# A change to a kernel

A Trainium2 kernel in raw Bass. Each change is traced through the code before it is run; then its result is given, and at the end why.

## The inputs

From the reference program:

~~~python
kernel_name = 'mk_cond_resid_d1_seqx_r2_4b7b71'
_drawn_inputs = setup_inputs
def setup_inputs(seed: int=0):
    np.random.seed(seed)
    _w = jnp.asarray
    def _rec_inputs():
        import jax
        import jax.numpy as jnp
        _rk = jax.random.key(seed)
        x = -0.000125 + 0.9999 * jax.random.normal(jax.random.fold_in(_rk, 1), (16, 512, 512), jnp.float32)
        _lenS = 512 - jax.random.randint(jax.random.fold_in(_rk, 7), (16,), 0, max(1, 512 // 4) + 1, jnp.int32)
        _lenS2 = 512 - jax.random.randint(jax.random.fold_in(_rk, 8), (16,), 0, max(1, 512 // 4) + 1, jnp.int32)
        itok_B_0_7 = jax.random.randint(jax.random.fold_in(_rk, 11), (16,), 0, 8, jnp.int32)
        return (x, itok_B_0_7)
    x, itok_B_0_7 = _rec_inputs()
    def _L0_cond_setup():
        import jax, jax.numpy as jnp
        import numpy as np
        IN, HID, OUT, PART, E = (512, 2048, 512, 128, 8)
        B, N = (16, 1024)
        key = jax.random.key(seed)
        ks = jax.random.split(key, 8)
        s1 = 1.0 / np.sqrt(IN)
        s2 = 1.0 / np.sqrt(HID)
        return {'x': jax.random.normal(ks[0], (B, N, IN), dtype=jnp.float32), 'indices': jax.random.randint(ks[1], (B,), 0, E, dtype=jnp.int64), 'W1': jax.random.uniform(ks[2], (IN, HID), jnp.float32, -s1, s1), 'b1': jax.random.uniform(ks[3], (HID,), jnp.float32, -s1, s1), 'W2': jax.random.uniform(ks[4], (HID, OUT - PART), jnp.float32, -s2, s2), 'b2': jax.random.uniform(ks[5], (OUT - PART,), jnp.float32, -s2, s2), 'We': jax.random.uniform(ks[6], (E, HID, PART), jnp.float32, -s2, s2), 'be': jax.random.uniform(ks[7], (E, PART), jnp.float32, -s2, s2)}
    _L0_cond_all = _L0_cond_setup()
    _L0_cond_in = {k: v for k, v in _L0_cond_all.items() if k in ('W1', 'b1', 'W2', 'b2', 'We', 'be')}
    del _L0_cond_all
    return {'x': x, 'itok_B_0_7': itok_B_0_7, 'L0_cond_W1': _L0_cond_in['W1'], 'L0_cond_b1': _L0_cond_in['b1'], 'L0_cond_W2': _L0_cond_in['W2'], 'L0_cond_b2': _L0_cond_in['b2'], 'L0_cond_We': _L0_cond_in['We'], 'L0_cond_be': _L0_cond_in['be']}
def setup_inputs(seed=0):
    import zlib
    import numpy as np
    out = dict(_drawn_inputs(seed))
    spreads = {}
    factors = {'L0_cond_b1': 6.363, 'L0_cond_b2': 4.872, 'L0_cond_be': 8.0}
    for name, (base, spread) in spreads.items():
        noise = np.random.default_rng([zlib.crc32(name.encode()), seed]).standard_normal(out[name].shape)
        drawn = base * np.exp(spread * noise) if base else spread * noise
        out[name] = jnp.asarray(drawn.astype(out[name].dtype))
    for name, factor in factors.items():
        out[name] = (out[name] * factor).astype(out[name].dtype)
    return out
~~~

## The kernel

This version passes the check below. Parts that the changes do not touch are left out, as marked.

~~~python
from contextlib import ExitStack
import concourse.bass as bass
from concourse import mybir
P = 128
B, N, IN, HID, OUT = 16, 512, 512, 2048, 512
PART, E = 128, 8
SHARED = OUT - PART
NH = N // 2
KC = IN // P
KH = KC // 2
HT = HID // P
OT = OUT // P
ST = SHARED // P
D = 4
C = HT // D
# ... lines 16 to 18 left out
PLAIN = 2
# ... lines 20 to 56 left out
def build(nc, x, idx, w1, w1f, w2, w2p, w2o, we, b1, b2, be, out):
    with ExitStack() as ctx:
        def sb(name, shape, dt):
            return ctx.enter_context(nc.sbuf_tensor(name, shape, dt))
        def sem(name):
            return ctx.enter_context(nc.semaphore(name))
# ... lines 63 to 69 left out
        w2_sums = sb("w2_sums", [P, 2, D, 4, 2, P], F16)
# ... lines 71 to 88 left out
        all_e_max = sb("all_e_max", [P, E], BF16)
# ... lines 90 to 102 left out
        e_scale = sb("e_scale", [P, 1], F32)
        out_inv = sb("out_inv", [P, 2], F32)
        scale = sb("scale", [P, 2, 2], F32)
        inv = sb("inv", [P, 2, 2], F32)
        undo1 = sb("undo1", [P, 2, D], F32)
        undo2 = sb("undo2", [P, 2, 2], F32)
        banks = ctx.enter_context(nc.psum_tensor("banks", [P, 2, 2, NH], F32))
        out_ps = ctx.enter_context(nc.psum_tensor("out_ps", [P, 2, N], F32))
        q_ps = ctx.enter_context(nc.psum_tensor("q_ps", [P, 4, 2, NH], F32))
        tops = q_ps[:, 3, 1]
        w1_tops, w2_tops, first_x_tops = tops[:, 0:D], tops[:, D:2 * D], tops[:, 2 * D:2 * D + KC]
        x_tops, e_tops, all_e_tops = tops[:, 12:14], tops[:, 14:15], tops[:, 16:16 + E]
        xy = out_ps[:, 1].rearrange("p (j n) -> p j n", j=2)
        late_x_tops = xy[:, 0, 0:2]
        heads = out_ps[:, 0].rearrange("p (j n) -> p j n", j=2)
        x_loaded = [sem("x_loaded_even"), sem("x_loaded_odd")]
        first_x_loaded = [sem(f"first_x_loaded{k}") for k in range(2)]
        w1_loaded = [sem(f"w1_loaded{d}") for d in range(D)]
        w1_rest_loaded = sem("w1_rest_loaded")
        w1_reloaded = sem("w1_reloaded")
        w2_reloaded = sem("w2_reloaded")
        w2_loaded = [sem(f"w2_loaded{d}") for d in range(D)]
# ... lines 125 to 131 stand in the diff
        ones_set = sem("ones_set")
        first_x_max_done = sem("first_x_max_done")
        first_x_all_done = sem("first_x_all_done")
        x_max_read = sem("x_max_read")
        x_max_done = sem("x_max_done")
        x_all_done = sem("x_all_done")
        w1_max_done = sem("w1_max_done")
        w1_all_done = sem("w1_all_done")
        w2_max_done = sem("w2_max_done")
        w2_all_done = sem("w2_all_done")
        e_max_done = sem("e_max_done")
        e_all_done = sem("e_all_done")
        all_e_max_done = sem("all_e_max_done")
        all_e_all_done = sem("all_e_all_done")
        all_e_step = sem("all_e_step")
        all_e_scaled = sem("all_e_scaled")
        first_step = sem("first_step")
        first_h_scaled = sem("first_h_scaled")
        x_step = sem("x_step")
        e_step = sem("e_step")
        x_scaled = sem("x_scaled")
        w1_scaled = sem("w1_scaled")
        w2_scaled = sem("w2_scaled")
        e_scaled = sem("e_scaled")
# ... lines 156 to 210 left out
        out_ready = [sem(f"out_ready{o}") for o in range(OT)]
        def place(r, part):
            return h_ring[:, r, part].rearrange("p a n -> p (a n)").bitcast(F32)
        def w1_raw(d):
            if d == 2:
                return x_raw[:, 1].rearrange("p k n -> p (k n)")
            if d == 3:
                return t_sum[:, :, :, :].rearrange("p a k n -> p (a k n)")
            return place(d, 1)
        s_sum = place(1, 1)
        w2_s_sum = t_sum[:, :, :, :].rearrange("p a k n -> p (a k n)").rearrange("p (g k n) -> p g k n", g=2, k=4)
        def w2_raw(d):
            if d < 2:
                raw = w2_sums[:, :, :, :, :, :].rearrange("p a d k j c -> p (a d k j c)").bitcast(F32)
                return raw[:, d * C * SHARED:(d + 1) * C * SHARED]
            return place(0, 1)[:, :C * SHARED] if d == 3 else kept[:, :, :, :].rearrange("p k j n -> p (k j n)")
        eh_raw = t_sum[:, :, :, :].rearrange("p a k n -> p (a k n)").rearrange("p (g k n) -> p g k n", g=2, k=4)
        es = e_raw[:, :, :].rearrange("p d n -> p (d n)").bitcast(F16).rearrange("p (a d n) -> p a d n", a=2, d=D)
        kept_xy = h_ring[:, :, :, :, :].rearrange("p r s a n -> p (r s a n)").bitcast(F32).rearrange(
            "p (q n) -> p q n", q=8)[:, :, 3 * NH:]
        KEPT_A, KEPT_B, KEPT_57 = slice(0, 2), slice(4, 6), slice(1, 5, 3)
        def s4_place(t, d, n):
# ... lines 233 to 238 stand in the diff
            if i in T_OF:
                return t_sum[:, T_OF[i]]
            return {P1: x_block(par, 0, 0), P2: x_block(par, 1, 0), P3: x_block(par, 1, 1)}[i]
        first_x = [t[:, :, :, :].rearrange("p i k n -> p (i k n)")[:, :KC * N].rearrange("p (k n) -> p k n", k=KC)
                   for t in (x_hi, x_lo)]
        def first_bank(n):
            if n % RING == 3:
                return out_ps[:, 0]
            bank = banks[:, n % RING] if n % RING < 2 else q_ps[:, 2]
            return bank.rearrange("p j n -> p (j n)")
        def flat(t, d, a, n):
            return t[:, d, a:a + n].rearrange("p a k j c -> p (a k j c)")
        def u_block(d, i, n):
            return u[:, d % 2, AT[i, n]]
        def u_flat(d):
            return u[:, d % 2].rearrange("p a j n -> p (a j n)")
        def u_tile(t, c):
            i, j = c // 2, c % 2
            a, z = AT[i, 0], AT[i, 1]
            return t[:, a:z + 1:z - a, j]
        def full(b):
            return not isinstance(b, int) or b >= FULL
        def first_full(b):
            return isinstance(b, int) and b == FULL
        def half_number(b, half):
            return 2 * (b - FULL) + half
        def plain(b):
            return isinstance(b, int) and b < PLAIN
        def group_free(engine, b, d):
            if d < D - 1:
                engine.wait_ge(l2_done, (D - 1) * b + d + 1)
            elif plain(b):
                engine.wait_ge(plain_summed, OT * b + OT)
            else:
                engine.wait_ge(q_summed, 4 * (b - PLAIN) + 4)
        def u_free(engine, b, d):
            if isinstance(b, int) and D * b + d - 2 < D * PLAIN:
                engine.wait_ge(h_lo_done, D * b + d - 1)
            else:
                engine.wait_ge(ht_lo_done, D * (b - PLAIN) + d - 1)
        def h_free(engine, b, d):
            if d >= 2:
                group_free(engine, b, d - 2)
            elif not (isinstance(b, int) and b == 0):
# ... lines 283 to 287 left out
        def _(sp):
# ... lines 289 to 295 left out
            def load_expert(b, par, after=None):
                e = sp.value_load(idx[0:1, bass.ds(b, 1)], min_val=0, max_val=E - 1)
                if after is not None:
                    sp.wait_ge(e_lo_done, after)
                sp.dma_start(e_raw[:, :, :].rearrange("p d n -> p (d n)"),
                             we[bass.ds(e, 1)].rearrange("a p n -> (a p) n")).then_inc(e_loaded, 16)
                sp.dma_start(be_sb[:, par:par + 1],
                             be[bass.ds(e, 1)].rearrange("a p n -> (a p) n")).then_inc(e_loaded, 16)
            def load_half(b, half, par=None):
                e = sp.value_load(idx[0:1, bass.ds(b, 1)], min_val=0, max_val=E - 1)
                if par is not None:
                    e_next = sp.value_load(idx[0:1, bass.ds(b + 1, 1)], min_val=0, max_val=E - 1)
# ... lines 308 to 314 left out
                sp.dma_start(eh_raw[:, :, 0:2].rearrange("p g k n -> p g (k n)"),
                             we[bass.ds(e, 1), :, v].rearrange("a p (g n) -> (a p) g n", g=2)).then_inc(eh_loaded, 16)
                if par is not None:
# ... lines 318 to 328 left out
            def reload_w1(d):
                if d > 0:
                    sp.wait_ge(s_lo_done, d)
                sp.dma_start(s_sum, w1[d]).then_inc(w1_reloaded, 16)
# ... lines 333 to 348 left out
                sp.dma_start(x_raw[:, 0, KH * k:KH * (k + 1)], x[0, :, KH * k:KH * (k + 1)]
                             ).then_inc(first_x_loaded[k], 16)
                sp.dma_start(w1_raw(0)[:, half * k:half * (k + 1)], w1f[:, half * k:half * (k + 1)]
                             ).then_inc(w1_rest_loaded if k else w1_loaded[0], 16)
            load_w1(1)
            sp.dma_start(b1_sb[:, :], b1).then_inc(b1_loaded, 16)
            load_w1(2)
            load_w1(3)
            load_w2(0)
            load_w2(1)
            load_w2(2)
            sp.wait_ge(w1_max_done, D)
            sp.wait_ge(first_l1_done, C)
            load_w2(3)
            load_expert(0, 0)
            sp.dma_start(b2_sb[:, :], b2).then_inc(b2_loaded, 16)
            sp.wait_ge(w1_lo_done, 3)
            for k in range(KC):
                load_x(1, 1, k)
            reload_w1(0)
            reload_w1(1)
            load_expert(1, 1, D)
            reload_w1(2)
# ... lines 372 to 380 stand in the diff
            load_expert(2, 0, 2 * D)
            reload_w2(0)
            reload_w2(1)
            store(1, 1, 0)
            store(1, 1, 1)
            reload_x(3, 1, 0)
            store(1, 1, 2)
            reload_x(3, 1, 1)
            store(1, 1, 3)
            reload_x(3, 1, 2)
            reload_x(3, 1, 3)
            e = sp.value_load(idx[0:1, FULL:FULL + 1], min_val=0, max_val=E - 1)
            sp.wait_ge(residual_done, FULL - 1)
            load_bias(e, 1)
            full_batch(3, 1)
            full_batch(4, 0)
            with sp.Fori(0, B // 2 - 3) as pair:
                full_batch(2 * pair + 5, 1)
                full_batch(2 * pair + 6, 0)
            full_batch(B - 1, 1, True)
            sp.wait_ge(q_mixed, 6 * (B - 1 - PLAIN) + 1)
            sp.dma_start(out[B - 1, 0, :, :NH], x_raw[:, 1, 0, :NH]).then_inc(out_stored[0], 16)
            for o in (1, 2, 3):
                store(B - 1, 1, o)
            sp.wait_ge(out_ready[0], B)
            sp.dma_start(out[B - 1, 0, :, NH:], x_raw[:, 1, 0, NH:]).then_inc(out_stored[0], 16)
            for o in range(OT):
                sp.wait_ge(out_stored[o], 16 * B if o > 0 else 16 * B + 16)
        @block.gpsimd
# ... lines 410 to 418 stand in the diff
                act.wait_ge(x_scaled, 1)
                nc.scalar.activation(first_x[0][:, k], x_raw[:, 0, k], ACT.Copy,
                                     scale=scale[:, 0, 0:1]).then_inc(first_x_hi, 1)
            def x_split(b, par, i):
                if i in T_OF:
                    act.wait_ge(t_added, 4 * (b - 1) + T_READY[i])
                if isinstance(b, int) and b == 1:
                    act.wait_ge(first_l1_done, HT)
                else:
                    act.wait_ge(l1_done, OPS * (strassen(b, 0) - 1) + i + 1)
                act.wait_ge(x_scaled, b + 1)
                nc.scalar.activation(x_hi[:, i], x_operand(par, i), ACT.Copy,
                                     scale=scale[:, par, 0:1]).then_inc(x_hi_done, 1)
            def w1_split(d, a=0, n=4):
                act.wait_ge(w1_scaled, d if d > 0 else D)
                if d == 0:
                    act.wait_ge(w1_reloaded, 16)
                raw = w1_raw(d) if d > 0 else s_sum
                nc.scalar.activation(flat(w1_hi, d, a, n), raw[:, a * BLOCK:(a + n) * BLOCK], ACT.Copy,
                                     scale=w1_scale[:, d:d + 1]).then_inc(w1_hi_done, 1)
            def s_split(d):
                act.wait_ge(s_added, 4 * d + 4)
                act.wait_ge(first_l1_done, C * d + C)
                nc.scalar.activation(flat(w1_hi, d, 3, 4), s_sum, ACT.Copy,
                                     scale=w1_scale[:, d:d + 1]).then_inc(s_hi_done, 1)
            def h_split(b, par, d):
                if isinstance(b, int) and b == 0:
                    act.wait_ge(first_h_scaled, 1)
                    act.wait_ge(first_gelu_done, C * d + C)
                else:
                    act.wait_ge(gelu_done, strassen(b, d) + 1)
                h_free(act, b, d)
                n = 3 * N if full(b) else C * N
                nc.scalar.activation(h_ring[:, d % 2, 0, 0, :n], u_flat(d)[:, :n], ACT.Copy,
                                     scale=scale[:, par, 1:2]).then_inc(h_hi_done, 1)
            def ht_split(b, par, d):
                if plain(b):
# ... lines 456 to 469 stand in the diff
            def q_keep(b, par):
                if plain(b):
                    return
                act.wait_ge(q_summed, 4 * (b - PLAIN) + 1)
                if not (isinstance(b, int) and b == PLAIN):
                    act.wait_ge(out_ready[1], b)
                nc.scalar.activation(u_mix[:, :], q_ps[:, 0, 0], ACT.Copy, scale=undo2[:, par, 0:1]).then_inc(q_kept, 1)
            def w2_split(d):
                act.wait_ge(w2_scaled, 1)
                nc.scalar.activation(w2_hi[:, d].rearrange("p c n -> p (c n)"), w2_raw(d), ACT.Copy,
                                     scale=w2_scale[:, :]).then_inc(w2_hi_done, 1)
            def e_split(b, d):
                act.wait_ge(e_scaled, b + 1)
                if not (isinstance(b, int) and b == 0):
                    if d < D - 1 or plain(b - 1):
                        group_free(act, b - 1, d)
                    else:
                        act.wait_ge(o_summed, 2 * (b - 1 - PLAIN) + 2)
                nc.scalar.activation(e_hi[:, d].rearrange("p c n -> p (c n)"), e_raw[:, d], ACT.Copy,
                                     scale=e_scale[:, :]).then_inc(e_hi_done, 1)
            def eh_split(b, half):
                act.wait_ge(eh_loaded, 32 * half_number(b, half) + 32)
                if first_full(b):
                    act.wait_ge(all_e_scaled, 1)
# ... lines 494 to 497 left out
            def s1_split(half):
                act.wait_ge(es_added, 4 * half + 1)
                for g in range(2):
                    done = nc.scalar.activation(s1_place(w2_hi, 2 * half + g, 1)[:, 0],
                                                eh_raw[:, g, 3].rearrange("p (j n) -> p j n", j=2), ACT.Copy,
                                                scale=w2_scale[:, :])
                done.then_inc(s1_hi_done, 1)
            def es_split(b, half):
                n = half_number(b, half)
                act.wait_ge(es_added, 4 * n + 3)
                if first_full(b) and half == 0:
# ... lines 509 to 518 left out
            def xy_keep(b, par, late):
                k = b - FULL
                act.wait_ge(xy_summed, 4 * k + (2 if late else 1))
                if not first_full(b):
# ... lines 523 to 526 left out
            def residual(b, par):
                if isinstance(b, int) and b == 0:
# ... lines 529 to 532 left out
                if full(b):
# ... lines 534 to 540 left out
            def keep(b, d, k):
                s = strassen(b, d)
                first = isinstance(b, int) and s == 0
# ... lines 544 to 556 left out
            def gelus(b, par, d):
                s = strassen(b, d)
                un = undo1[:, par, d:d + 1]
                act.wait_ge(c22_added, s + 1)
                for j in range(2):
                    t = u_block(d, 1, 1)[:, j]
                    nc.scalar.activation(t, t, ACT.Gelu, scale=un, bias=b1_sb[:, C * d + 2 + j:C * d + 3 + j])
                act.wait_ge(l1_done, OPS * s + P4 + 1)
                u_free(act, b, d)
                for j in range(2):
                    done = nc.scalar.activation(u_block(d, 1, 0)[:, j], banks[:, BANK_A, j], ACT.Gelu, scale=un,
                                                bias=b1_sb[:, C * d + 2 + j:C * d + 3 + j])
                done.then_inc(c21_read, 1)
            def last_gelus(b, par, d):
                s = strassen(b, d)
                un = undo1[:, par, d:d + 1]
                act.wait_ge(c12_added, s + 1)
                for j in range(2):
                    t = u_tile(u[:, d % 2], j)
                    done = nc.scalar.activation(t, t, ACT.Gelu, scale=un,
                                                bias=b1_sb[:, C * d + j:C * d + j + 1])
                done.then_inc(gelu_done, 1)
            def full_batch(b, par, last=False):
                for i in (P4,) if first_full(b) else (P5, P7, P4):
                    x_split(b, par, i)
                keep(b, 0, 0)
                h_split(b - 1, 1 - par, 3)
                x_split(b, par, P3)
                keep(b, 0, 1)
# ... lines 586 to 596 stand in the diff
                keep(b, 1, 1)
                residual(b, par)
                keep(b, 1, 2)
                ht_split(b, par, 0)
                gelus(b, par, 1)
                last_gelus(b, par, 1)
                keep(b, 2, 0)
                h_split(b, par, 1)
                eh_split(b, 1)
# ... lines 606 to 615 stand in the diff
                es_split(b, 1)
                keep(b, 3, 1)
                xy_keep(b, par, True)
                keep(b, 3, 2)
                ht_split(b, par, 2)
                gelus(b, par, 3)
                if not last:
                    x_split(b + 1, 1 - par, P1)
                    x_split(b + 1, 1 - par, P2)
                last_gelus(b, par, 3)
                if not last:
                    x_split(b + 1, 1 - par, P6)
            def batch(b, par, last=False, sums=False, w2_s=False):
                keep(b, 0, 0)
                h_split(b - 1, 1 - par, 3)
                if isinstance(b, int) and b == 1:
                    w2_split(3)
                    e_split(0, 3)
                keep(b, 0, 1)
                ht_split(b - 1, 1 - par, 3)
                keep(b, 0, 2)
                if sums:
                    s_split(1)
                if w2_s:
                    w2_s_split(0)
                gelus(b, par, 0)
                last_gelus(b, par, 0)
# ... lines 643 to 652 left out
                if w2_s:
                    w2_s_split(1)
                gelus(b, par, 1)
                last_gelus(b, par, 1)
# ... lines 657 to 666 left out
                gelus(b, par, 2)
                last_gelus(b, par, 2)
# ... lines 669 to 678 left out
                gelus(b, par, 3)
# ... lines 680 to 682 left out
                last_gelus(b, par, 3)
                if isinstance(b, int) and b == 1:
# ... lines 685 to 724 left out
            batch(2, 0, w2_s=True)
# ... lines 726 to 735 left out
        def _(dve):
            def top(to, of):
                return nc.vector.tensor_reduce(to, of, AX.X, ALU.max, apply_absolute_value=True)
# ... lines 739 to 748 left out
            def first_x_top(k):
                dve.wait_ge(first_x_loaded[k // KH], 16)
                top(first_x_max[:, k:k + 1], x_raw[:, 0, k]).then_inc(first_x_max_done, 1)
# ... lines 752 to 754 left out
            def x_top(b, par, loads):
                dve.wait_ge(x_loaded[par], 64 * loads)
                top(x_max[:, 0:1], x_raw[:, par].rearrange("p k n -> p (k n)")).then_inc(x_max_read, 1)
                dve.wait_ge(x_max_read, b)
                h_top(b)
            def e_top(b):
                dve.wait_ge(e_loaded, 32 * (b + 1))
                top(e_max[:, :], e_raw[:, :, :].rearrange("p d n -> p (d n)")).then_inc(e_max_done, 1)
            def w1_top(d):
# ... lines 764 to 766 left out
                top(w_max[:, d:d + 1], w1_raw(d)).then_inc(w1_max_done, 1)
            def w2_top(d):
                dve.wait_ge(w2_loaded[d], 16)
                top(w_max[:, D + d:D + d + 1], w2_raw(d)).then_inc(w2_max_done, 1)
            def x_scales(b, par):
                base = 2 * b - 2
                dve.wait_ge(x_all_done, b + 1)
                of = late_x_tops if full(b - 1) else x_tops
                nc.vector.tensor_scalar(exps[:, :], of.bitcast(I32), EXP_MASK, None, ALU.bitwise_and
                                        ).then_inc(x_step, 1)
                dve.wait_ge(x_step, base + 1)
                nc.vector.tensor_scalar(inv[:, par].bitcast(I32), exps[:, :], EXP_MIN, -float(TOP_SUMS << 23),
                                        ALU.max, ALU.add).then_inc(x_step, 1)
                dve.wait_ge(x_step, base + 2)
                nc.vector.tensor_scalar(scale[:, par].bitcast(I32), inv[:, par].bitcast(I32), -1.0, float(254 << 23),
                                        ALU.mult, ALU.add)
                if full(b):
                    nc.vector.tensor_scalar(undo2[:, par], out_inv[:, :], inv[:, par, 1:2], None, ALU.mult)
                nc.vector.tensor_scalar(undo1[:, par], w1_inv[:, :], inv[:, par, 0:1], None, ALU.mult
                                        ).then_inc(x_scaled, 1)
            def e_scales(b, par):
                dve.wait_ge(e_all_done, b + 1)
                power(e_tops, e_exps[:, :], out_inv[:, 1:2], e_scale[:, :], TOP, e_step, 2 * b)
                nc.vector.tensor_scalar(undo2[:, par], out_inv[:, :], inv[:, par, 1:2], None, ALU.mult
# ... lines 791 to 798 stand in the diff
                dve.wait_ge(all_e_step, 1)
                nc.vector.tensor_tensor(all_e_top[:, :], all_e_top[:, :], w2_top_all[:, :], ALU.max
                                        ).then_inc(all_e_step, 1)
                dve.wait_ge(all_e_step, 2)
                dve.wait_ge(e_scaled, FULL)
                power(all_e_top[:, :], e_exps[:, :], out_inv[:, 1:2], all_e_scale[:, :], TOP_SUMS, all_e_step, 2
                      ).then_inc(all_e_scaled, 1)
            def first_x_scale():
                dve.wait_ge(first_x_all_done, 1)
                nc.vector.tensor_reduce(first_top[:, :], first_x_tops, AX.X, ALU.max).then_inc(first_step, 1)
                dve.wait_ge(first_step, 1)
                power(first_top[:, :], exps[:, 0:1], inv[:, 0, 0:1], scale[:, 0, 0:1], TOP_SUMS, first_step, 1
                      ).then_inc(x_scaled, 1)
            def w1_scales(d, base):
                dve.wait_ge(w1_all_done, 1 if d == 1 else D)
                power(w1_tops[:, d:d + 1], w_exps[:, :], w1_inv[:, d:d + 1], w1_scale[:, d:d + 1], TOP_SUMS,
                      first_step, base)
                nc.vector.tensor_scalar(undo1[:, 0, d:d + 1], w1_inv[:, d:d + 1], inv[:, 0, 0:1], None, ALU.mult
                                        ).then_inc(w1_scaled, 1)
            def first_h_top():
                base = 5
                dve.wait_ge(w1_max_done, D)
                nc.vector.tensor_reduce(w1_top_all[:, :], w_max[:, :D], AX.X, ALU.max).then_inc(first_step, 1)
# ... lines 822 to 824 left out
                top(h_base[:, :], b1_sb[:, :])
# ... lines 826 to 844 left out
            def add_t(b, par):
                b11, b12, b21, b22 = (x_block(par, k, n) for k in (0, 1) for n in (0, 1))
                base = 4 * (b - 1)
                if isinstance(b, int) and b == 1:
                    dve.wait_ge(w1_lo_done, D)
                elif isinstance(b, int) and b == PLAIN:
                    dve.wait_ge(x_lo_done, OPS * (b - 1))
                elif isinstance(b, int) and b == PLAIN + 1:
# ... lines 853 to 864 left out
            def w1_split(d, a=0, n=4):
                dve.wait_ge(w1_hi_done, a // 2 + 1 if d == 1 else d + 1 if d > 0 else D + 1)
                raw = w1_raw(d) if d > 0 else s_sum
                split_lo(flat(w1_lo, d, a, n), raw[:, a * BLOCK:(a + n) * BLOCK], w1_scale[:, d:d + 1],
# ... lines 869 to 894 left out
            def h_split(b, d, par):
                dve.wait_ge(h_hi_done, D * b + d + 1)
                n = 3 * N if full(b) else C * N
                split_lo(h_ring[:, d % 2, 0, 1, :n], u_flat(d)[:, :n], scale[:, par, 1:2],
                         h_ring[:, d % 2, 0, 0, :n]).then_inc(h_lo_done, 1)
            def add_ht(b, d):
# ... lines 901 to 903 left out
                base = 4 * (D * (b - PLAIN) + d)
# ... lines 905 to 912 left out
            def ht_split(b, d, par):
                if plain(b):
                    return
                dve.wait_ge(ht_hi_done, D * (b - PLAIN) + d + 1)
# ... lines 917 to 923 left out
            def add_es(b, half):
# ... lines 925 to 930 left out
                if first_full(b):
# ... lines 932 to 965 left out
            def w2_s_split(half):
                dve.wait_ge(w2_s_hi_done, half + 1)
                hi, lo = (w2_sums[:, a, 2 * half:2 * half + 2].rearrange("p d k j c -> p (d k j c)") for a in (0, 1))
# ... lines 969 to 987 left out
            def finish(b, par, o):
                if plain(b):
                    dve.wait_ge(plain_summed, OT * b + o + 1)
                else:
                    dve.wait_ge(o_summed, 2 * (b - PLAIN) + o - 1)
# ... lines 993 to 997 left out
            def mix(b, par, bank):
# ... lines 999 to 1002 left out
                k = b - PLAIN
# ... lines 1004 to 1014 left out
                elif bank == 1:
# ... lines 1016 to 1020 left out
                elif bank == 2:
# ... lines 1022 to 1032 left out
            def mix_c12(b, par):
                if plain(b):
                    return
                k = b - PLAIN
# ... lines 1037 to 1078 left out
            def take_p3(b, par):
                k, c12 = b - FULL, r_tiles(par)[1]
                dve.wait_ge(q_summed, 4 * (b - PLAIN) + 4)
# ... lines 1082 to 1084 left out
            def full_batch(b, par, loads=None):
                sure = full(b - 1)
                for i in (P4,) if first_full(b) else (P5, P7, P4):
# ... lines 1088 to 1137 left out
                if loads is not None:
                    x_top(b + 1, 1 - par, loads)
# ... lines 1140 to 1142 left out
                if loads is not None:
                    x_scales(b + 1, 1 - par)
                ht_split(b, 2, par)
                if loads is not None:
                    x_split(b + 1, 1 - par, P1)
                c12(b, 3)
                if loads is not None:
                    x_split(b + 1, 1 - par, P2)
                    add_t(b + 1, 1 - par)
                    x_split(b + 1, 1 - par, P6)
            def batch(b, par, loads=None, sums=False, w2_s=False):
                c11(b, 0)
                h_split(b - 1, 3, 1 - par)
                if isinstance(b, int) and b == 1:
                    w2_split(3)
                    e_split(0, 3)
                add_ht(b - 1, 3)
                if w2_s:
                    all_e_tops_of(6)
                if not sums:
                    e_top(b)
                if sums:
                    add_s(1)
                if w2_s:
                    add_w2_s(0)
                c22(b, 0)
                ht_split(b - 1, 3, 1 - par)
                if sums:
                    s_split(1)
                    e_top(b)
                if w2_s:
                    w2_s_split(0)
                    all_e_tops_of(7)
                c12(b, 0)
                if sums:
                    all_e_tops_of(0)
# ... lines 1179 to 1186 stand in the diff
                e_split(b, 1)
                if sums:
                    add_s(2)
                if w2_s:
                    add_w2_s(1)
                c22(b, 1)
                ht_split(b, 0, par)
                mix(b - 1, 1 - par, 1)
                if sums:
                    s_split(2)
                if w2_s:
                    w2_s_split(1)
# ... lines 1199 to 1204 stand in the diff
                finish(b - 1, 1 - par, 3)
                c11(b, 2)
                mix(b - 1, 1 - par, 3)
                h_split(b, 1, par)
                add_ht(b, 1)
                e_split(b, 2)
                e_split(b, 3)
                if sums:
                    add_s(3)
                c22(b, 2)
                if sums:
                    all_e_tops_of(2)
                ht_split(b, 1, par)
# ... lines 1218 to 1227 stand in the diff
                    x_scales(b + 1, 1 - par)
                add_ht(b, 2)
                if loads is not None:
                    add_t(b + 1, 1 - par)
                c22(b, 3)
                ht_split(b, 2, par)
                if sums:
                    all_e_tops_of(4)
                if loads is not None:
                    x_split(b + 1, 1 - par, P1)
                    x_split(b + 1, 1 - par, P2)
                c12(b, 3)
                if loads is not None:
                    for i in (P6, P5, P7):
                        x_split(b + 1, 1 - par, i)
                if isinstance(b, int) and b == 1:
                    x_split(b + 1, 1 - par, P4)
                    x_split(b + 1, 1 - par, P3)
                    all_e_tops_of(5)
            nc.vector.memset(ones[:, :], 1.0).then_inc(ones_set, 1)
            for k in range(KC):
                first_x_top(k)
            first_x_scale()
# ... lines 1251 to 1279 left out
            x_top(1, 1, 1)
# ... lines 1281 to 1293 left out
            batch(2, 0, 2, w2_s=True)
# ... lines 1295 to 1317 left out
        def _(pe):
# ... lines 1319 to 1322 left out
            def first_group():
                raw = w1_raw(0).rearrange("p (k c m) -> p k c m", k=KC, c=C)
                for k in range(KC):
# ... lines 1326 to 1328 left out
                    for c in range(C):
                        last = nc.tensor.matmul(first_bank(c), raw[:, k, c], x_raw[:, 0, k],
# ... lines 1331 to 1333 left out
                        if k == 0 and c == 2:
                            pe.wait_ge(first_x_max_done, KC)
                            total(first_x_tops, first_x_max[:, :]).then_inc(first_x_all_done, 1)
                        if k == KH and c == 0:
                            w1_total(1)
            def first_layer1(d, c):
# ... lines 1340 to 1342 left out
                elif c == 0:
# ... lines 1344 to 1352 left out
            def layer1(b, d, i):
                s = strassen(b, d)
                begun = not (isinstance(b, int) and s == 0)
                if isinstance(b, int) and b == 1:
# ... lines 1357 to 1383 left out
            def plain_unit(b, d, o, c):
# ... lines 1385 to 1387 left out
                if first and not (isinstance(b, int) and b == 0):
                    pe.wait_ge(out_ready[o], b)
                elif first and o == 2:
# ... lines 1391 to 1401 left out
            def product_unit(b, d, i):
                bank, n = Q_PLACE[i]
                if d == 0 and n == 0:
                    if not (isinstance(b, int) and b == PLAIN):
                        if bank < 3:
                            pe.wait_ge(q_taken, 3 * (b - 1 - PLAIN) + bank + 1)
                        elif not full(b):
                            pe.wait_ge(out_ready[0], b)
                    elif bank < 2:
                        pe.wait_ge(out_ready[bank], b)
                if d == 0 and i == P1 and not (isinstance(b, int) and b == PLAIN):
                    pe.wait_ge(q_kept, b - PLAIN)
                part = 0 if i in (P1, P2, P3) else 1
                k, t = H_BLOCK[i]
                for j in range(2):
# ... lines 1417 to 1419 left out
                    else:
                        hi, lo = (w2_sums[:, a, d, W2_SUM[i], j] for a in (0, 1))
                    at = (2 * AT[k, t] + j) * NH
                    opens = d == 0 and j == 0 and i in Q_OPENS and not (full(b) and i == P3)
# ... lines 1424 to 1428 left out
            def mixed_unit(b, d, i):
                k, begun = b - FULL, not first_full(b)
                half, opens = 0, False
                if i in HALF_A:
# ... lines 1433 to 1439 left out
                    elif opens:
                        pe.wait_ge(xy_kept, 2 * k + 2)
                        if not (isinstance(b, int) and b == B - 1):
                            pe.wait_ge(x_scaled, b + 2)
                elif i in HALF_B:
# ... lines 1445 to 1451 left out
                elif i == P3:
# ... lines 1453 to 1470 left out
                if i == P5 and d % 2 == 0 and first_full(b):
                    pe.wait_ge(s1_lo_done, d // 2 + 1)
                part = 0 if i in (P1, P2, P3) else 1
                for j in range(2):
                    if i in (P1, P2):
                        hi, lo = (t[:, d, (0 if i == P1 else 2) + j] for t in (e_hi, e_lo))
                    elif i == P3:
                        hi, lo = (s4_place(t, d, 1)[:, 0, j] for t in (w2_hi, w2_lo))
                    elif i == P5:
                        hi, lo = (s1_place(t, d, 1)[:, 0, j] for t in (w2_hi, w2_lo))
                    elif i == P4:
# ... lines 1482 to 1491 left out
                elif i in (P5, P6) and d % 2 == 1:
                    done.then_inc(xy_summed, 1)
                elif i == P2 and d == D - 1:
                    done.then_inc(r_summed, 1)
                return done
            def full_unit(b, d, unit, units):
# ... lines 1498 to 1502 left out
                if unit == of_t[0]:
                    pe.wait_ge(ht_lo_done, D * (b - PLAIN) + d + 1)
                done = mixed_unit(b, d - back, i) if pair else product_unit(b, d, i)
                if unit == len(units) - 1 and d < D - 1:
                    done.then_inc(l2_done, 1)
            def layer2(b, d, unit):
                if full(b):
                    return full_unit(b, d, unit, ODD if d % 2 else EVEN)
                if plain(b):
                    if unit == 0:
                        pe.wait_ge(h_lo_done, D * b + d + 1)
                        if b == 0:
                            pe.wait_ge(w2_lo_done, d + 1)
                    done, end = plain_unit(b, d, unit // C, unit % C), OT * C - 1
                else:
                    end = sum(Q_UNITS) - 1
                    if unit == 0:
                        pe.wait_ge(h_lo_done, D * b + d + 1)
                    if unit == 2:
                        pe.wait_ge(ht_lo_done, D * (b - PLAIN) + d + 1)
                        if isinstance(b, int) and b == PLAIN:
                            pe.wait_ge(w2_s_lo_done, d // 2 + 1)
                    if unit < 6:
                        done = product_unit(b, d, (P1, P2, P6, P5, P7, P4)[unit])
                    elif unit < end:
                        done = plain_unit(b, d, 2 + (unit - 6) // C, (unit - 6) % C)
# ... lines 1529 to 1534 stand in the diff
                if unit == end and d < D - 1:
                    done.then_inc(l2_done, 1)
            def total(to, of, start=True):
                return nc.tensor.matmul(to, ones[:, :P], of, start=start, stop=True, skip_group_check=True)
            def w1_total(d):
                pe.wait_ge(w1_max_done, 1 if d == 1 else D)
                total(w1_tops[:, d:d + 1], w_max[:, d:d + 1]).then_inc(w1_all_done, 1)
            def x_total(b):
                pe.wait_ge(x_max_done, b + 1)
                if full(b - 1):
                    pe.wait_ge(xy_kept, 2 * (b - 1 - FULL) + 2)
                    total(late_x_tops, x_max[:, :]).then_inc(x_all_done, 1)
                else:
                    total(x_tops, x_max[:, :], b <= PLAIN).then_inc(x_all_done, 1)
            def e_total(b):
                pe.wait_ge(e_max_done, b + 1)
                total(e_tops, e_max[:, :], isinstance(b, int) and b <= PLAIN).then_inc(e_all_done, 1)
            def step(b, d, last=False):
                b2, d2 = (b, d - LAG) if d >= LAG else (b - 1, d - LAG + D)
                unit = 0
                for i in range(OPS):
                    layer1(b, d, i)
                    if d == D - 1 and i == (P7 if full(b) else P6) and not last:
                        x_total(b + 1)
                    for _ in range((UNITS if plain(b2) else FULL_UNITS[d2 % 2] if full(b2) else Q_UNITS)[i]):
                        layer2(b2, d2, unit)
# ... lines 1561 to 1569 stand in the diff
                    first_layer1(1, c)
                    if c == 1:
                        x_total(0)
                        for d in (2, 3, 0):
                            w1_total(d)
                for c in range(C):
                    first_layer1(2, c)
                for c in range(C):
                    first_layer1(3, c)
                    if c == 0:
                        pe.wait_ge(w2_max_done, D)
                        total(w2_tops, w_max[:, D:2 * D]).then_inc(w2_all_done, 1)
                    if c == 2:
                        e_total(0)
                for unit in range(OT * C):
                    layer2(0, 0, unit)
                x_total(1)
                for unit in range(OT * C):
                    layer2(0, 1, unit)
            pe.wait_ge(ones_set, 1)
            for _ in range(WARM):
                nc.tensor.matmul(out_ps[:, 1, :N // 2], ones[:, :P], ones[:, :], start=True, stop=True)
            first_batch()
# ... lines 1593 to 1604 left out
def kernel(x, itok_B_0_7, L0_cond_W1, L0_cond_b1, L0_cond_W2, L0_cond_b2, L0_cond_We, L0_cond_be):
# ... lines 1606 to 1621 left out
    arrays = {
# ... lines 1623 to 1628 left out
        "w2o": by_group(np.asarray(L0_cond_W2)[:, 2 * P:]).reshape(2, 2, P, C * P).transpose(0, 2, 1, 3).reshape(2, P, HID // 2),
        "we": by_group(L0_cond_We).transpose(0, 2, 1, 3, 4, 5).reshape(E, P, HID),
        "b1": by_group(np.asarray(L0_cond_b1).reshape(HID, 1)).transpose(1, 0, 2, 3, 4).reshape(P, HT),
        "b2": np.asarray(L0_cond_b2).reshape(ST, P).T,
        "be": np.asarray(L0_cond_be).reshape(E, P, 1),
# ... lines 1634 to 1642 left out
~~~

## The check

Each version is built for the chip and then run in the instruction-level simulator with its race detector on. The run must end, and the outputs must be finite and agree with the reference within bounds. A version can fail by a data race, a semaphore race, a deadlock, NaN or inf, wrong values, a read of memory that it has not written, or a refusal by the build. The simulator fills memory that was never written with NaN and refuses most reads of bytes that still belong to an earlier tile. The race detector takes semaphore waits and drains, with what follows from them, as order. Queue order serves between TensorE's matmuls and transposes, except in the row-tile case below; on another engine it does not order a compute instruction's write after an earlier compute instruction's read, whatever the distance. It also counts as data races, when nothing orders them, two engines on one PSUM bank and 32-partition quadrant, reads included; two matmuls from different row tiles of one tiling mode into one bank and quadrant; and two Pool instructions in which different Q7 cores both read or both write the same 16 partitions, the cores being counted from each operand's start partition. A wait on an engine's compute instruction covers its earlier compute instructions. Most reads of SBUF or PSUM bytes last written under another tensor's name are refused, padding included.

## Change 1, to the kernel above

~~~diff
--- before.py
+++ after.py
@@ -125,7 +125,7 @@
         e_loaded = sem("e_loaded")
         b1_loaded = sem("b1_loaded")
         b2_loaded = sem("b2_loaded")
-        all_e_loaded = sem("all_e_loaded")
+        all_e_loaded = [sem("all_e_loaded_even"), sem("all_e_loaded_odd")]
         eh_loaded = sem("eh_loaded")
         be_loaded = sem("be_loaded")
         out_stored = [sem(f"out_stored{o}") for o in range(OT)]
@@ -233,6 +233,9 @@
             return t[:, d:d + n, 0:2, P:2 * P]
         def s1_place(t, d, n):
             return t[:, d:d + n, 0:2, 2 * P:3 * P]
+        def all_e_raw(e):
+            raw = w2_sums[:, :, :, :, :, :].rearrange("p a d k j c -> p (a d k j c)").bitcast(F32)
+            return raw[:, (e % 2) * HID:(e % 2 + 1) * HID]
         def x_block(par, kh, nh):
             return x_raw[:, par, KH * kh:KH * (kh + 1), NH * nh:NH * (nh + 1)]
         def x_operand(par, i):
@@ -372,9 +375,9 @@
             store(0, 0, 0)
             store(0, 0, 1)
             reload_x(2, 0, 0)
+            reload_w1(3)
             store(0, 0, 2)
             reload_x(2, 0, 1)
-            reload_w1(3)
             store(0, 0, 3)
             reload_x(2, 0, 2)
             reload_x(2, 0, 3)
@@ -410,9 +413,9 @@
         def _(pool):
             pool.wait_ge(w2_lo_done, D)
             for e in range(E):
-                if e > 0:
-                    pool.wait_ge(all_e_max_done, e)
-                nc.gpsimd.dma_start(place(0, 1), we[e]).then_inc(all_e_loaded, 16)
+                if e > 1:
+                    pool.wait_ge(all_e_max_done, e - 1)
+                nc.gpsimd.dma_start(all_e_raw(e), we[e]).then_inc(all_e_loaded[e % 2], 16)
         @block.scalar
         def _(act):
             def first_x_split(k):
@@ -456,14 +459,13 @@
                     return
                 act.wait_ge(ht_added, 4 * (D * (b - PLAIN) + d) + 4)
                 if d % 2 == 0:
-                    if isinstance(b, int) and b == PLAIN and d == 0:
-                        act.wait_ge(all_e_max_done, E)
-                    elif full(b) and not (first_full(b) and d == 0):
+                    if full(b) and not (first_full(b) and d == 0):
                         act.wait_ge(t_freed, 2 * (b - FULL) + d // 2)
                 nc.scalar.activation(h_ring[:, d % 2, 1, 0], u_flat(d), ACT.Copy,
                                      scale=scale[:, par, 1:2]).then_inc(ht_hi_done, 1)
             def w2_s_split(half):
                 act.wait_ge(w2_s_added, 4 * half + 4)
+                act.wait_ge(all_e_max_done, E)
                 nc.scalar.activation(w2_sums[:, 0, 2 * half:2 * half + 2].rearrange("p d k j c -> p (d k j c)"),
                                      w2_s_sum.rearrange("p g k n -> p (g k n)"), ACT.Copy, scale=w2_scale[:, :]
                                      ).then_inc(w2_s_hi_done, 1)
@@ -586,11 +588,11 @@
                 keep(b, 0, 2)
                 eh_split(b, 0)
                 ht_split(b - 1, 1 - par, 3)
-                if first_full(b):
-                    s1_split(0)
                 gelus(b, par, 0)
                 last_gelus(b, par, 0)
                 keep(b, 1, 0)
+                if first_full(b):
+                    s1_split(0)
                 h_split(b, par, 0)
                 es_split(b, 0)
                 q_keep(b - 1, 1 - par)
@@ -606,10 +608,10 @@
                 keep(b, 2, 1)
                 ht_split(b, par, 1)
                 keep(b, 2, 2)
+                gelus(b, par, 2)
+                last_gelus(b, par, 2)
                 if first_full(b):
                     s1_split(1)
-                gelus(b, par, 2)
-                last_gelus(b, par, 2)
                 keep(b, 3, 0)
                 h_split(b, par, 2)
                 xy_keep(b, par, False)
@@ -791,8 +793,8 @@
                                         ).then_inc(e_scaled, 1)
             def all_e_tops_of(*experts):
                 for e in experts:
-                    dve.wait_ge(all_e_loaded, 16 * e + 16)
-                    top(all_e_max[:, e:e + 1], place(0, 1)).then_inc(all_e_max_done, 1)
+                    dve.wait_ge(all_e_loaded[e % 2], 16 * (e // 2) + 16)
+                    top(all_e_max[:, e:e + 1], all_e_raw(e)).then_inc(all_e_max_done, 1)
             def all_e_scales():
                 dve.wait_ge(all_e_all_done, 1)
                 nc.vector.tensor_reduce(all_e_top[:, :], all_e_tops, AX.X, ALU.max).then_inc(all_e_step, 1)
@@ -1179,8 +1181,6 @@
                 c11(b, 1)
                 h_split(b, 0, par)
                 e_scales(b, par)
-                if w2_s:
-                    all_e_scales()
                 add_ht(b, 0)
                 mix(b - 1, 1 - par, 0)
                 e_split(b, 0)
@@ -1199,6 +1199,8 @@
                 c12(b, 1)
                 if sums:
                     all_e_tops_of(1)
+                if w2_s:
+                    all_e_scales()
                 mix(b - 1, 1 - par, 2)
                 mix_c12(b - 1, 1 - par)
                 finish(b - 1, 1 - par, 2)
@@ -1218,10 +1220,10 @@
                 if sums:
                     s_split(3)
                 c12(b, 2)
+                if loads is not None:
+                    x_top(b + 1, 1 - par, loads)
                 if sums:
                     all_e_tops_of(3)
-                if loads is not None:
-                    x_top(b + 1, 1 - par, loads)
                 c11(b, 3)
                 h_split(b, 2, par)
                 if loads is not None:
@@ -1529,6 +1531,7 @@
                     else:
                         if d == 0:
                             pe.wait_ge(e_scaled, b + 1)
+                            pe.wait_ge(all_e_scaled, 1)
                         elif d == 1:
                             pe.wait_ge(x_scaled, b + 2)
                         done = product_unit(b, d, P3)
@@ -1561,9 +1564,10 @@
                         unit += 1
                 if d == 0 and not full(b):
                     e_total(b)
-                    if b == PLAIN:
-                        pe.wait_ge(all_e_max_done, E)
-                        total(all_e_tops, all_e_max[:, :]).then_inc(all_e_all_done, 1)
+                if d == 1 and isinstance(b, int) and b == PLAIN:
+                    pe.wait_ge(all_e_max_done, E)
+                    pe.wait_ge(e_scaled, b + 1)
+                    total(all_e_tops, all_e_max[:, :]).then_inc(all_e_all_done, 1)
             def first_batch():
                 first_group()
                 for c in range(C):
~~~

### Trace

**Step 1. The hunks in order.**
1. `all_e_loaded` becomes a pair of semaphores, even and odd.
2. New `all_e_raw(e)`: one half of `w2_sums`, viewed as F32.
3. sp: `reload_w1(3)` moves ahead of `store(0, 0, 2)`.
4. Pool: the expert loads go to `all_e_raw(e)`, wait `all_e_max_done >= e - 1` from e = 2, and increment by parity.
5. ACT `ht_split` loses `all_e_max_done >= E` at PLAIN, d = 0. ACT `w2_s_split` gains that wait.
6. ACT `full_batch`: `s1_split(0)` moves after `keep(b, 1, 0)`.
7. ACT `full_batch`: `s1_split(1)` moves after `last_gelus(b, par, 2)`.
8. DVE `all_e_tops_of`: new source and new wait values.
9. DVE `batch`: `all_e_scales()` leaves the place after `e_scales`.
10. DVE `batch`: it now follows `c12(b, 1)`.
11. DVE `batch`: `x_top` goes ahead of `all_e_tops_of(3)`.
12. PE `layer2`: a wait `all_e_scaled >= 1` before P3 at d = 0.
13. PE `step`: the `all_e_tops` total moves from d = 0 to d = 1, with an `e_scaled` wait.

**Step 2. Does the new place fit?** `w2_sums` is `[P, 2, D, 4, 2, P]` F16: 2·4·4·2·128 = 8192 F16 per partition, or 4096 F32. `all_e_raw(0)` is 0:2048 and `all_e_raw(1)` is 2048:4096; HID = 2048. `we[e]` is `[P, HID]` after the host reshape. The shape is legal and in bounds, and no memory is added.

**Step 3. Is anything live there when the first load lands?** `w2_raw(0)` and `w2_raw(1)` occupy F32 columns 0:3072 of the same tensor. Pool begins with `pool.wait_ge(w2_lo_done, D)`. The lo halves of all four groups are then made, and each lo follows its hi, so the raw W2 is consumed. The name is the same, `w2_sums`, so a read after the DMA meets bytes written under that name. That line closes it.

**Step 4. Loads against reads.** e = 0 and e = 1 are issued without a further wait, into different halves. e = 2 waits `all_e_max_done >= 1`, so expert 0 has been read from the even half. e = 5 waits 4, so expert 3 has been read from the odd half. e = 7 waits 6, so expert 5 has been read. On the reading side, e = 0 waits even >= 16, e = 1 waits odd >= 16, e = 6 waits even >= 64, e = 7 waits odd >= 64. Could two DMAs in flight share one semaphore, the hazard the Trainium skill's DMA page describes for intermediate counts? On the even one, e = 2 starts only after the top of expert 0, which itself waited for 16. One DMA per semaphore is in flight, so the counts are exact.

**Step 5. Which DVE trips produce `all_e_max_done`?** Each `top` increments it by 1. In `batch(1, …)` with `sums`: experts 0 after `c12(b, 0)`, 1 after `c12(b, 1)`, 2 after `c22(b, 2)`, 3 in d = 2, 4 after `ht_split(b, 2, par)`, and 5 at the end. That gives 6. In `batch(2, 0, 2, w2_s=True)`: `all_e_tops_of(6)` follows `add_ht(b - 1, 3)`, giving 7. Expert 7 stands here:

`if w2_s:` / `w2_s_split(0)` / `all_e_tops_of(7)`

So the eighth increment comes only after DVE's own `w2_s_split(0)` in program order. No hunk touches these lines.

**Step 6. What does the new ACT wait need?** ACT `w2_s_split(half)` now reads: `act.wait_ge(w2_s_added, 4 * half + 4)`, then `act.wait_ge(all_e_max_done, E)`, with E = 8, and only after that the activation that does `.then_inc(w2_s_hi_done, 1)`. ACT `batch(2, 0, w2_s=True)` calls `w2_s_split(0)` after `keep(b, 0, 2)`.

DVE `w2_s_split(half)` opens with `dve.wait_ge(w2_s_hi_done, half + 1)`; for half = 0 that is >= 1. Values when both arrive: `all_e_max_done` = 7, `w2_s_hi_done` = 0. ACT needs 8, and the eighth is DVE's `top` of expert 7. DVE stands at `w2_s_hi_done >= 1` in front of that `top`, and the increment is ACT's activation behind its wait. The Trainium skill's PSUM page calls the VectorE and ScalarE queues strict FIFO, so neither moves past its wait.

Could something else supply either count? All eight experts' tops are printed, one each, and Pool issues exactly E loads. `w2_s_hi_done` is incremented in the printed ACT function alone. An extra top in lines left out would need a ninth count of an expert already read, which nothing printed suggests. The cycle closes on every schedule.

**Step 7. Did the old form have this cycle?** The old ACT `w2_s_split` waited only on `w2_s_added`. The count of 8 was asked for by ACT in `ht_split` at PLAIN, d = 0, called after `last_gelus(b, par, 1)` or thereabouts, well past the first split; DVE had passed expert 7 by then. Moving the wait to an earlier point in ACT's order makes the cycle.

**Step 8. Why the wait is there.** ACT writes `w2_sums[:, 0, 0:2]`, which is F32 0:1024, inside the even half; DVE writes `w2_sums[:, 1, 0:2]`, F32 2048:3072, inside the odd half, where expert 7 sits. The wait guards real bytes, but DVE's order puts the guarded read behind the write.

**Step 9. The remaining places, briefly.** `reload_w1(3)` waits `s_lo_done >= 3`, which comes from DVE `s_split(2)`, ahead of `finish(b - 1, 1 - par, 2)`; no cycle with `store(0, 0, 2)`. The dropped wait in `ht_split` guarded `place(0, 1)`, which the experts no longer use. `x_top` ahead of `all_e_tops_of(3)` needs `x_loaded`, from sp, which does not wait for expert 3 in printed lines. The PE total at d = 1 and the P3 wait on `all_e_scaled` come later in batch 2 or after it, past the stop. The `s1_split` moves are in `full_batch`, which is never reached.

**Step 10. Weighing.** A race before batch 2 would be met first, but steps 3 and 4 close the new accesses made until then. What remains is the two-engine cycle of step 6: ACT holds for `all_e_max_done` 8 at 7, DVE holds for `w2_s_hi_done` 1 at 0. It is certain on every schedule. The forecast is that the run stops in batch 2 with ACT and DVE waiting on each other.

Verdict before the run: it deadlocks (chance of passing: 3 in 100).

### Result

The version deadlocked.

~~~text
DeadlockException: Deadlock detected!
simulate(): machine quiescent with 46 timeline(s) still parked — deadlock:
  core 0 I-167: parked on SemWait { wait: SyncWait { sync_type: semaphore, id: 178, ant_name: Some("w2_s_lo_done"), wait_mode: sem_ge_imm, wait_value: Some(1), wait_reg: None }, receive_overhead_ns: 0 }
  core 0 I-2526: parked on SemWait { wait: SyncWait { sync_type: semaphore, id: 177, ant_name: Some("w2_s_hi_done"), wait_mode: sem_ge_imm, wait_value: Some(1), wait_reg: None }, receive_overhead_ns: 7 }
  core 0 I-5203: parked on SemWait { wait: SyncWait { sync_type: semaphore, id: 187, ant_name: Some("c21_read"), wait_mode: sem_ge_imm, wait_value: Some(5), wait_reg: None }, receive_overhead_ns: 29 }
[cut]
~~~

## Trying a fix

Step 6 found this. I-2526 is DVE's `w2_s_hi_done >= 1`; I-167 and I-5203 await `w2_s_lo_done` and `c21_read`, likely downstream; the rest is cut. Expert 7's top must precede DVE's `w2_s_split(0)`; dropping ACT's new wait would expose live bytes.

~~~diff
--- before.py
+++ after.py
@@ -1174,6 +1174,6 @@
                     e_top(b)
                 if w2_s:
+                    all_e_tops_of(7)
                     w2_s_split(0)
-                    all_e_tops_of(7)
                 c12(b, 0)
                 if sums:
~~~

Expert 7's load needs six tops, all from batch 1, so DVE can supply the eighth count before it waits. ACT's wait, then `w2_s_hi_done`, orders both writes into `w2_sums` after the tops. No count or byte changes. The main risk lies past the old stop: the moved `s1_split` calls against left-out DVE lines, and the later `all_e_scales`. Those look compatible, so a pass is likely. Chance of passing: 82 in 100.

The patched version passed the check.

The run confirms that the reorder ends the deadlock and that the whole passes; it was not run on a chip. It tests no hunk alone, and the forecast's "look compatible" for `s1_split` rested on left-out lines. The patch cures the fault: both waits stay and nothing of the change is given up. Calling `all_e_tops_of(6, 7)` at the place of `all_e_tops_of(6)` is another candidate, not run.

## Why change 1 failed

The deciding rule is the order in the code, with the in-order queues that step 6 takes from the Trainium skill's PSUM page: a wait on one engine cannot be met by an increment that stands, on another engine, behind a wait for what the first wait holds back. Before the change the experts were loaded into `place(0, 1)`, so ACT's `w2_s_split` needed only `w2_s_added`. A chip would likewise hang (not run).

The trace in hindsight. The forecast was right, and step 6 decided it. Step 7's place for ACT's old wait, "after `last_gelus(b, par, 1)` or thereabouts", is a guess, since those lines of `batch` are left out, and it is very likely false. DVE runs `ht_split(b, 0, par)`, which waits for ACT's `ht_split` through `ht_hi_done`, ahead of `c12(b, 1)`, and ACT's `last_gelus(b, par, 1)` waits for `c12_added`; ACT's `ht_split` at d = 0 must then come before it. Step 7's conclusion, that the old form had no such cycle, stands, since the old version passed the check. Step 9's remark on `x_loaded` leans on unprinted lines. The result settles the cycle; the pass of the patched version shows that the remaining hunks, taken together, do not fail the check. The trace named no second fault.

To carry over. When a wait is added, or moved to an earlier instruction on one engine, find the increment that meets it and check that nothing in front of that increment waits, directly or through other engines, for what the held instruction or a later one on its engine produces.
